# A change to a kernel

A Trainium2 kernel in raw Bass. Each change is traced through the code before it is run; then its result is given, and at the end why.

## The inputs

The reference program's inputs, by name, type and shape:

~~~text
L0_attn_x: float32 [2, 2048, 512]
L0_attn_Wq: float32 [512, 512]
L0_attn_Wkv: float32 [512, 128]
L0_attn_Wk: float32 [128, 512]
L0_attn_Wv: float32 [128, 512]
L0_attn_Wo: float32 [512, 512]
L0_ffn_gate_w: float32 [512, 32]
L0_ffn_w_gate: float32 [32, 512, 352]
L0_ffn_w_up: float32 [32, 512, 352]
L0_ffn_w_down: float32 [32, 352, 512]
L0_ffn_sw_gate: float32 [512, 704]
L0_ffn_sw_up: float32 [512, 704]
L0_ffn_sw_down: float32 [704, 512]
L1_attn_W_in: float32 [512, 1536]
L1_attn_b_in: float32 [1536]
L1_attn_W_out: float32 [512, 512]
L1_attn_b_out: float32 [512]
L1_attn_gamma: float32 [512]
L1_attn_beta: float32 [512]
L1_ffn_router_weight: float32 [8, 512]
L1_ffn_sh_gate: float32 [2048, 512]
L1_ffn_sh_up: float32 [2048, 512]
L1_ffn_sh_down: float32 [512, 2048]
L1_ffn_r_gate: float32 [256, 512]
L1_ffn_r_up: float32 [256, 512]
L1_ffn_r_down: float32 [512, 256]
~~~

## The kernel

This version passes the check below. Parts that the changes do not touch are left out, as marked.

~~~python
from contextlib import ExitStack
import concourse.bass as bass
import numpy as np
from concourse import mybir
ALU = mybir.AluOpType
ACT = mybir.ActivationFunctionType
AX = mybir.AxisListType
F32 = mybir.dt.float32
F32R = mybir.dt.float32r
I32 = mybir.dt.int32
U32 = mybir.dt.uint32
P = 128
D = 512
KC = D // P
B, S = 2, 2048
T = B * S
TILES = T // P
# ... lines 18 to 27 left out
E, TOPK, NG, TOPG, EPG = 32, 6, 4, 2, 8
# ... lines 29 to 34 left out
MINT = 4
MAXT = T * TOPK // P + E * MINT
NIDS = 4
IDROW = MAXT // NIDS
# ... lines 39 to 46 left out
def mask_table():
# ... lines 48 to 54 left out
    rows = [row(0, True), row(1, False), row(2, False), row(4, True)]
    return np.where(np.stack(rows), 0.0, NEG).astype(np.float32)
# ... lines 57 to 63 left out
    def sem(name):
        sems.append(nc.alloc_semaphore(name))
        return sems[-1]
    sb = lambda name, shape, dt=F32: ctx.enter_context(nc.sbuf_tensor(name, shape, dt))
# ... lines 68 to 71 left out
def mm3(pe, out, lhs, rhs, first, last, **kw):
    pe.matmul(out, lhs[0], rhs[1], start=first, stop=False, **kw)
# ... lines 74 to 76 left out
    def __init__(self, eng, sem, base=0):
        self.eng, self.sem, self.base, self.n = eng, sem, base, 0
# ... lines 79 to 83 left out
def at(ap, i):
    rest = " ".join("bcdefg"[:len(ap.shape) - 1])
    first = rest.split()[0]
    return ap[bass.ds(i, 1)].rearrange(f"a {rest} -> (a {first}) {' '.join(rest.split()[1:])}")
def rstd_chain(dve, c, mv, r, tmp):
# ... lines 89 to 94 left out
    c(dve.tensor_scalar(tmp[:, :], tmp[:, :], -0.5, 1.5, ALU.mult, ALU.add))
# ... lines 96 to 98 left out
def phase_front(nc, env):
    ctx, sb, ps, sem = scope(nc)
# ... lines 101 to 105 left out
    xn_v = env.xn_d[0:T, :].rearrange("(g j p) d -> g p j d", p=P, j=GT)
    v_v = env.v_d.rearrange("(g j p) d -> g p j d", p=P, j=GT)
    with ctx:
# ... lines 109 to 119 left out
        wg = [sb(f"f_wg{h}", [P, KC, E], F32R) for h in range(2)]
# ... lines 121 to 128 left out
        x_in = [sem(f"f_x_in{i}") for i in range(2)]
# ... lines 130 to 140 left out
        weights = [
# ... lines 142 to 145 left out
            (env.gate_w.rearrange("(c p) n -> p c n", p=P), wg, KC, E),
# ... lines 147 to 161 left out
        def _(sp):
# ... lines 163 to 166 left out
            for b in range(2):
                sp.dma_start(x_sb[b][:, :, :], x_v[b]).then_inc(x_in[b], 16)
            def group(g, b, tok, more):
                pick = (lambda d: d[g]) if isinstance(g, int) else (lambda d: at(d, g))
                sp.wait_ge(normed, g + 3)
                sp.dma_start(pick(xn_v), xn[b][:, :, :]).then_inc(xn_out[b], 16)
                if more:
                    sp.dma_start(x_sb[b][:, :, :], at(x_v, g + 2)).then_inc(x_in[b], 16)
# ... lines 175 to 185 left out
            with sp.Fori(0, GROUPS // 2 - 1) as gp:
                for b in range(2):
                    group(2 * gp + b, b, bass.ds((2 * gp + b) * G, G), True)
# ... lines 189 to 191 left out
        def _(pool):
# ... lines 193 to 196 left out
            with pool.Fori(0, GROUPS // 2) as gp:
                for b in range(2):
                    pool.wait_ge(xn_out[b], 16 * gp + 16)
                    pool.sem_inc(xn_free, 1)
                    pool.wait_ge(st_out[b], 112 * gp + 112)
                    pool.sem_inc(st_free, 1)
        @block.scalar
        def _(act):
# ... lines 205 to 220 left out
            with act.Fori(0, GROUPS // 2 - 1) as gp:
# ... lines 222 to 226 left out
        def _(dve):
            dve.sem_inc(normed, 2)
            dve.sem_inc(xn_free, 2)
            dve.sem_inc(st_free, 2)
            dve.sem_inc(lo_done, RING)
# ... lines 232 to 235 left out
            class Norm:
# ... lines 237 to 239 left out
                def stats(self, j):
                    if j == 0:
                        dve.wait_ge(x_in[self.b], 16 * self.gp + 16)
                    self.c(dve.bn_stats(st[:, j, :], x_sb[self.b][:, j, :]))
                def variance(self):
# ... lines 245 to 249 left out
                    dve.tensor_scalar(var[:, :], mv[:, :, 1], EPS, None, ALU.add).then_inc(var_ready, 1)
# ... lines 251 to 268 left out
            def lo(g, b, n=None):
                for j in range(ITEMS):
                    if j == 4:
                        dve.wait_ge(full, g * ITEMS + j + 1)
                        dve.tensor_copy(env.logits[:, bass.ds(g * GT, GT), :],
                                        psum(b, j)[:, 0:GT * E].rearrange("p (j e) -> p j e", e=E))\
# ... lines 275 to 294 left out
            with dve.Fori(0, GROUPS // 2 - 1) as gp:
# ... lines 296 to 300 left out
        def _(pe):
            pe.wait_ge(id_step, 2)
            pe.wait_ge(w_used, len(weights))
            with pe.Fori(0, GROUPS // 2) as gp:
                for b in range(2):
# ... lines 306 to 319 left out
                    for j in range(GT):
                        for c in range(KC):
                            ins = mm3(pe, o[:, j * E:(j + 1) * E], x2(c, slice(j * P, j * P + P)),
# ... lines 323 to 335 left out
                    pe.wait_ge(lo_done, g * ITEMS + 6 + RING)
                    for m in range(4):
                        o = out(10 + m)
                        ins = mm3(pe, o[:, :], [wk[h][:, 0, m * P:(m + 1) * P] for h in range(2)],
                                  [lat[h][:, :] for h in range(2)], True, True)
                        ins.then_inc(full, 1)
                    for j in range(GT):
                        o = out(14 + j)
                        ins = mm3(pe, o[:, :], [lat[h][:, j * P:(j + 1) * P] for h in range(2)],
                                  [wv[h][:, 0, :] for h in range(2)], True, True)
                        ins.then_inc(full, 1)
def phase_route(nc, env, first_loads, first_built, first_split):
    ctx, sb, ps, sem = scope(nc)
    TE = TILES * E
    with ctx:
        lc = sb("r_lc", [P, TILES, NG, EPG])
        gmax = sb("r_gmax", [P, TILES, NG])
        cmp = sb("r_cmp", [P, TILES, NG])
        rank = sb("r_rank", [P, TILES, NG])
        v8 = sb("r_v8", [P, TILES, 8])
        i8 = sb("r_i8", [P, TILES, 8], U32)
        i8f = sb("r_i8f", [P, TILES, 8])
        ex = sb("r_ex", [P, TILES, TOPK])
        wsum = sb("r_wsum", [P, TILES])
        eid = sb("r_eid", [P, E])
        hot = [sb(f"r_hot{k}", [P, TILES, E]) for k in range(TOPK)]
        hit = sb("r_hit", [P, TILES, E])
        before = sb("r_before", [P, P])
        ones = sb("r_ones", [P, P])
        one_row = sb("r_one_row", [P, TE])
        cnt = sb("r_cnt", [P, E, TILES])
        run = sb("r_run", [P, E, TILES])
        start = sb("r_start", [P, E])
        tot = sb("r_tot", [P, E])
        nt_i = sb("r_nt_i", [P, E], I32)
        nt_s = sb("r_nt_s", [P, E], I32)
        nt = sb("r_nt", [P, E])
        last = sb("r_last", [P, E])
        base = sb("r_base", [P, E])
        pos = sb("r_pos", [P, TILES, E])
# ... lines 376 to 381 stand in the diff
        pc = ps("r_pc", [P, 2, 512])
        dve_step, c_ready, e_in, e_out = sem("r_dve"), sem("r_c"), sem("r_e_in"), sem("r_e_out")
        hits, counted, zeroed = sem("r_hits"), sem("r_counted"), sem("r_zeroed")
        block = ctx.enter_context(nc.Block())
        te = lambda t: t.rearrange("p t e -> p (t e)")
        @block.gpsimd
        def _(pool):
            c = Chain(pool, c_ready)
            c(pool.iota(eid[:, :], [[1, E]], base=0, channel_multiplier=0,
                        allow_small_or_imprecise_dtypes=True))
            c(pool.iota(env.tokid[:, :], [[P, TILES]], base=0, channel_multiplier=1,
                        allow_small_or_imprecise_dtypes=True))
            c(pool.memset(ones[:, :], 1.0))
            c(pool.memset(one_row[:, :], 1.0))
            c(pool.memset(spare[:, :, 1], 0.0))
            c(pool.iota(spare[:, :, 0], [[1, P]], base=T, channel_multiplier=0,
                        allow_small_or_imprecise_dtypes=True))
            c(pool.memset(before[:, :], 1.0))
            c(pool.memset(zrow[:, :], 0.0))
            c.wait()
            c(pool.affine_select(out=before[:, :], in_=before[:, :], compare_op=ALU.is_gt, fill=0.0,
                                 base=0, pattern=[[1, P]], channel_multiplier=-1))
            first_built(pool)
        @block.sync
        def _(sp):
            first_loads(sp)
            sp.wait_ge(c_ready, 9)
            rows = env.ids_d.rearrange("(h r n) a -> h r (n a)", n=P, h=NIDS)
            for h in range(NIDS):
                sp.dma_start(rows[h], spare[:, :, :].rearrange("r n a -> r (n a)")).then_inc(zeroed, 16)
            sums = env.acc_d.rearrange("(i p) d -> p i d", p=P)
            for i in range(0, TILES + 1, 11):
                sp.dma_start(sums[:, i:i + 11, :], zrow[:, :].unsqueeze(1).to_broadcast([P, 11, D])).then_inc(zeroed, 16)
            sp.dma_start(env.xn_d[T:T + P, :], zrow[:, :]).then_inc(zeroed, 16)
            sp.wait_ge(zeroed, 16 * (NIDS + 4))
        @block.scalar
        def _(act):
            first_split(act)
            act.wait_ge(e_in, 1)
# ... lines 421 to 431 left out
        def _(dve):
            c = Chain(dve, dve_step)
            def do(ins):
                c(ins)
                c.wait()
# ... lines 437 to 440 left out
            for h in range(NG):
                for lo, hi, op in ((0, h, ALU.is_gt), (h + 1, NG, ALU.is_ge)):
# ... lines 443 to 447 left out
                    do(dve.tensor_tensor(rank[:, :, lo:hi], rank[:, :, lo:hi], cmp[:, :, lo:hi], ALU.add))
            do(dve.tensor_scalar(rank[:, :, :], rank[:, :, :], TOPG - 0.5, NEG, ALU.is_gt, ALU.mult))
            do(dve.tensor_tensor(lc[:, :, :, :], lc[:, :, :, :],
                                 rank[:, :, :].unsqueeze(3).to_broadcast([P, TILES, NG, EPG]), ALU.add))
            flat = lc[:, :, :, :].rearrange("p t g e -> p t (g e)")
            for t in range(TILES):
                c(dve.max(v8[:, t, :], flat[:, t, :]))
            c.wait()
            for t in range(TILES):
                ins = dve.max_index(i8[:, t, :], v8[:, t, :], flat[:, t, :])
                c(ins)
            c.wait()
            dve.sem_inc(e_in, 1)
            do(dve.tensor_copy(i8f[:, :, :], i8[:, :, :]))
            dve.wait_ge(c_ready, 9)
            for k in range(TOPK):
                c(dve.tensor_tensor(hot[k][:, :, :], i8f[:, :, k:k + 1].to_broadcast([P, TILES, E]),
                                    eid[:, :].unsqueeze(1).to_broadcast([P, TILES, E]), ALU.is_equal))
            c.wait()
            do(dve.tensor_tensor(hit[:, :, :], hot[0][:, :, :], hot[1][:, :, :], ALU.add))
            for k in range(2, TOPK):
                do(dve.tensor_tensor(hit[:, :, :], hit[:, :, :], hot[k][:, :, :], ALU.add))
            dve.sem_inc(hits, 1)
            dve.wait_ge(e_out, 1)
            do(dve.tensor_scalar(ex[:, :, :], ex[:, :, :], 1.0, None, ALU.add))
            do(dve.reciprocal(ex[:, :, :], ex[:, :, :]))
            do(dve.tensor_reduce(wsum[:, :], ex[:, :, :], AX.X, ALU.add))
            do(dve.reciprocal(wsum[:, :], wsum[:, :]))
            do(dve.tensor_tensor(env.wexp[:, :, :], ex[:, :, :],
                                 wsum[:, :].unsqueeze(2).to_broadcast([P, TILES, TOPK]), ALU.mult))
            dve.wait_ge(counted, 1)
            do(dve.tensor_copy(cnt[:, :, :].rearrange("p e t -> p t e"),
                               pc[:, :, :].rearrange("p h (t e) -> p (h t) e", e=E)))
            do(dve.tensor_tensor_scan(run[:, :, :].rearrange("p e t -> p (e t)"), one_row[:, :],
                                      cnt[:, :, :].rearrange("p e t -> p (e t)"), 0.0, ALU.mult, ALU.add))
            c(dve.memset(start[:, 0:1], 0.0))
            do(dve.tensor_copy(start[:, 1:E], run[:, 0:E - 1, TILES - 1]))
            do(dve.tensor_tensor(tot[:, :], run[:, :, TILES - 1], start[:, :], ALU.subtract))
            do(dve.tensor_scalar(nt_i[:, :], tot[:, :], float(P - 1), None, ALU.add))
            do(dve.tensor_scalar(nt_s[:, :], nt_i[:, :], 7, None, ALU.logical_shift_right))
            do(dve.tensor_scalar(nt[:, :], nt_s[:, :], float(MINT), None, ALU.max))
            do(dve.tensor_tensor_scan(last[:, :], one_row[:, 0:E], nt[:, :], 0.0, ALU.mult, ALU.add))
# ... lines 490 to 496 stand in the diff
            do(dve.tensor_tensor(pos[:, :, :].rearrange("p t e -> p e t"), run[:, :, :],
                                 base[:, :].unsqueeze(2).to_broadcast([P, E, TILES]), ALU.add))
            do(dve.tensor_tensor(te(pos[:, :, :]), te(pos[:, :, :]),
                                 pr[:, :, :].rearrange("p h n -> p (h n)"), ALU.add))
# ... lines 501 to 507 stand in the diff
    QR = 3
    N = TILES * NH
    HH = NH // 2
    GH = 4
    NGR = NH // GH
    KW = PERSIST + P
    W = 2 * P + PERSIST
    ST = 3 * HD
    LAG = 5
    SR = 3
    PR = 3
    TR = 8
    CH = (0, P + PERSIST)
    ON_ACT = (1, 3, 5)
    ON_DVE = tuple(p for p in range(HH) if p not in ON_ACT)
    with ctx:
        qs = [sb(f"a_q{i}", [ST, NH, P], F32R) for i in range(QR)]
        ks = sb("a_k", [ST, R, NH, KW], F32R)
        vb = [sb(f"a_v{i}", [P, NH, HD]) for i in range(R)]
        kp = sb("a_kp", [ST, B, NH, PERSIST], F32R)
        vd = sb("a_vd", [P, B, 2, HD])
        vp = [sb(f"a_vp{i}", [P, 2, HH, HD]) for i in range(B)]
        sel = sb("a_sel", [NH, NGR, GH, HD])
        mask = [sb(f"a_mask{i}", [P, W]) for i in range(4)]
        rl = [sb(f"a_rl{i}", [P, P]) for i in range(2)]
        wo = [sb(f"a_wo{h}", [P, KC, D], F32R) for h in range(2)]
        wraw = env.raw_gu0[:, :, :, :].rearrange("p c a m -> p (c a m)")[:, 0:KC * D].rearrange("p (c n) -> p c n", c=KC)
        k_once, v_once, mask_in, wo_in = sem("a_k_once"), sem("a_v_once"), sem("a_mask_in"), sem("a_wo_in")
        cleared, vp_low, pers_ready = sem("a_cleared"), sem("a_vp_low"), sem("a_pers_ready")
        raw_cleared = sem("a_raw_cleared")
        wo_hi, wo_split = sem("a_wo_hi"), sem("a_wo_split")
        q_in = [sem(f"a_q_in{i}") for i in range(QR)]
        kv_in = [sem(f"a_kv_in{i}") for i in range(R)]
        s_full, s_used, p_ready, pp_ready = sem("a_s_full"), sem("a_s_used"), sem("a_p_ready"), sem("a_pp_ready")
        pT_full, pT_act, pT_dve, pv_done = sem("a_pT_full"), sem("a_pT_act"), sem("a_pT_dve"), sem("a_pv_done")
        rl_ready, x_full, x_out, pers_done = sem("a_rl_ready"), sem("a_x_full"), sem("a_x_out"), sem("a_pers_done")
        spread_full, r_ready, o_ready = sem("a_spread_full"), sem("a_r_ready"), sem("a_o_ready")
        o_hi, o_split, y_full, y_ready = sem("a_o_hi"), sem("a_o_split"), sem("a_y_full"), sem("a_y_ready")
        y_out = [sem(f"a_y_out{i}") for i in range(2)]
# ... lines 547 to 634 left out
        slot6 = [sb(f"a_slot6{i}", [P, TOPK], I32) for i in range(2)]
# ... lines 636 to 664 left out
        def _(pool):
            def gather(u, half):
                pool.wait_ge(p_ready, u * NH + (half + 1) * HH)
                if u:
                    pool.wait_ge(x_full, u)
                pool.tensor_copy(pp[half][:, :].rearrange("p (h k) -> p h k", h=HH), pr[half][:, :, P:P + PERSIST])\
                    .then_inc(pp_ready, 1)
            def scatter(u, ks_):
                for k in ks_:
                    pool.indirect_dma_start(
                        env.ids_d, bass.IndirectOffsetOnAxis(ap=slot6[u % 2][:, k:k + 1].bitcast(U32), axis=0),
                        pair[u % 2][:, k, :], None).then_inc(scat[u % 2], 16)
            for u in range(TILES):
                gather(u, 0)
                if u >= 2:
                    pool.wait_ge(scat[u % 2], 16 * TOPK * (u // 2))
                pool.tensor_copy(slot6[u % 2][:, :], env.slot_i[:, u, :]).then_inc(copied, 1)
# ... lines 682 to 685 left out
                gather(u, 1)
# ... lines 687 to 861 left out
        def _(dve):
            dve.wait_ge(mask_in, 64)
            def top(s):
# ... lines 865 to 870 left out
                dve.tensor_tensor_reduce(out=sm[s % SR][:, :], in0=psS[s % SR][:, PERSIST:2 * KW], in1=m[:, :],
                                         scale=-SCALE, scalar=3.0e38, op0=ALU.add, op1=ALU.min,
# ... lines 873 to 884 left out
                    dve.wait_ge(x_full, u - 1)
                dve.reciprocal(rl[u % 2][:, 0:NH], rs[u % 2][:, :]).then_inc(rl_ready, 1)
            def divide(u):
                dve.wait_ge(pers_done, u + 1)
                dve.wait_ge(r_ready, u + 1)
                if u:
                    dve.wait_ge(o_split, u)
                dve.tensor_tensor(o[:, :, :], psO[:, :, :], rb[:, :, :], ALU.mult).then_inc(o_ready, 1)
            def out_lo(u):
                dve.wait_ge(o_hi, u + 1)
                dve.tensor_tensor(oT[1][:, :, :], o[:, :, :], f(oT[0][:, :, :]), ALU.subtract)\
                   .then_inc(o_split, 1)
            def finish(u):
                if u >= 2:
                    dve.wait_ge(y_out[u % 2], 16 * (u // 2))
                dve.wait_ge(y_full, u + 1)
                dve.tensor_copy(y[u % 2][:, :], psXY[:, :]).then_inc(y_ready, 1)
            dve.wait_ge(wo_hi, 1)
            dve.tensor_tensor(wo[1][:, :, :], wraw[:, :, :], f(wo[0][:, :, :]), ALU.subtract).then_inc(wo_split, 1)
            for s in range(SR):
                top(s)
            for s in STEPS:
                if s + SR < N:
                    top(s + SR)
                if (u := tile_of(s, X_AT - 3)) is not None:
                    invert(u)
                if s < N:
                    copy_out(s)
                if (u := tile_of(s, X_AT + 4)) is not None:
                    divide(u)
                if (u := tile_of(s, X_AT + 5)) is not None:
                    out_lo(u)
                if (u := tile_of(s, X_AT + 12)) is not None:
                    finish(u)
def phase_experts(nc, env):
    ctx, sb, ps, sem = scope(nc, (env.w0_in,))
    with ctx:
        raw_gu = [env.raw_gu0, sb("e_rawgu1", [P, KC, 2, M])]
        raw_d = [env.raw_d0, sb("e_rawd1", [P, MC, D])]
        pairs = [sb(f"t_ids{i}", [IDROW, P, 2]) for i in range(NIDS)]
        gu = [[sb(f"e_gu{i}{h}", [P, KC, 2, M], F32R) for h in range(2)] for i in range(2)]
        wd = [[sb(f"e_wd{i}{h}", [P, MC, D], F32R) for h in range(2)] for i in range(2)]
# ... lines 927 to 932 stand in the diff
        hv = sb("e_h", [P, M])
        hT = [sb(f"e_hT{h}", [P, MC, P], F32R) for h in range(2)]
        y = sb("e_y", [P, D])
        yw = sb("e_yw", [P, D])
        psX = ps("e_psX", [P, KC, P])
        psH = ps("e_psH", [P, MC, P])
        psG = ps("e_psG", [P, D])
        psU = ps("e_psU", [P, D])
        psY = ps("e_psY", [P, D])
        pt = ps("t_pt", [P, NIDS, 2, P])
        CR = 3
        done = lambda i: i + 1 + CR
        cleared, passed, begun = sem("e_cleared"), sem("e_passed"), sem("e_begun")
# ... lines 946 to 952 stand in the diff
        y_full, y_ready, y_free, y_out = sem("e_y_full"), sem("e_y_ready"), sem("e_y_free"), sem("e_y_out")
        ws_ready, to_ready, yw_ready = sem("e_ws_ready"), sem("e_to_ready"), sem("e_yw_ready")
        block = ctx.enter_context(nc.Block())
        def first_of(eng, e, most=MAXT, least=0):
            e = slice(e, e + 1) if isinstance(e, int) else bass.ds(e, 1)
            return eng.value_load(env.first[0:1, e], min_val=least, max_val=most)
        def experts(eng, begin, tile, split, load, finish):
            def one(e, half, b, start=None):
                first = isinstance(start, int)
                if start is None:
                    start = first_of(eng, e, MAXT - MINT)
                end = []
                begin(e)
                for j in range(3):
                    def part():
                        if j == 1:
                            end.append(first_of(eng, e + 1))
                        if not (isinstance(e, int) and e == E - 1):
                            split(e + 1, half + b, 1 - b, start, j)
                    tile(start + j, b, b if j == 2 else None if first else 1 - b, j, part)
                with eng.Fori(start + 3, end[0]) as i:
                    tile(i, b, b, 2, lambda: None)
                if not (isinstance(e, int) and e + 3 >= E):
                    load(e + 3, 1 - b)
                return end[0]
            load(0, 0)
            load(1, 1)
            for j in range(3):
                split(0, 0, 0, None, j)
            load(2, 0)
            one(0, 0, 0, 0)
            with eng.Fori(0, E // 2 - 2) as ep:
                end = one(2 * ep + 1, ep, 1)
                one(2 * ep + 2, ep + 1, 0, end)
            end = None
            for e in range(E - 3, E):
                end = one(e, e // 2, e % 2, end)
            finish(end, 1)
        nothing = lambda *_: None
        @block.gpsimd
        def _(pool):
# ... lines 994 to 1008 stand in the diff
                pool.tensor_copy(ws[:, :], env.wslot[:, one(i)]).then_inc(ws_ready, 1)
            def add(i):
                if not isinstance(i, int) or i:
                    pool.wait_ge(y_out, 16 * i)
                    pool.sem_inc(y_free, 1)
                pool.tensor_copy(to[:, :], env.ids[:, one(i)]).then_inc(to_ready, 1)
                pool.wait_ge(yw_ready, done(i))
                pool.wait_ge(to_ready, i + 1)
                pool.sem_inc(passed, 1)
                pool.indirect_dma_start(env.acc_d, bass.IndirectOffsetOnAxis(ap=to[:, :].bitcast(U32), axis=0),
# ... lines 1019 to 1030 stand in the diff
                add(end + k)
# ... lines 1032 to 1037 stand in the diff
            for h in range(NIDS):
                sp.dma_start(pairs[h][:, :, :].rearrange("r n a -> r (n a)"), rows[h]).then_inc(ids_in, 16)
            sp.wait_ge(cleared, 1)
            def part_of(e, b, part):
                wgt = lambda w: w[e] if isinstance(e, int) else at(w, e)
                if part < 2:
                    w = (env.w_gate, env.w_up)[part]
                    sp.dma_start(raw_gu[b][:, :, part, :], wgt(w).rearrange("(c p) m -> p c m", p=P)).then_inc(w_in[b], 16)
                else:
                    sp.dma_start(raw_d[b][:, 0:MC - 1, :],
                                 wgt(env.w_down)[0:2 * P, :].rearrange("(c p) n -> p c n", p=P)).then_inc(w_in[b], 16)
                    sp.dma_start(raw_d[b][0:MR, MC - 1, :], wgt(env.w_down)[2 * P:M, :]).then_inc(w_in[b], 16)
            def load(e, b):
                if isinstance(e, int) and e == 1:
                    for part in range(3):
                        part_of(e, b, part)
            def ahead(e, half, b, start, part):
                if start is None or isinstance(e, int) and e + 1 >= E:
                    return
                if part == 0:
                    sp.wait_ge(w_split, e)
                    sp.sem_inc(begun, 1)
                sp.wait_ge(xT_full, done(start + part))
                sp.sem_inc(begun, 1)
                part_of(e + 1, 1 - b, part)
            def tile(i, b, old, j, part):
                part()
            def finish(n, b):
                sp.dma_start(env.gu_raw0[:, :], env.wgu0[:, 0:2 * KC * P]).then_inc(env.gu0_in, 16)
                for h in range(2):
                    sp.dma_start(f(env.x0[h][:, :, :]), env.xT_d[h, 0]).then_inc(env.x0_in, 16)
            experts(sp, nothing, tile, ahead, load, finish)
        @block.tensor
        def _(pe):
            def turn_h(i):
                pe.wait_ge(h_ready, done(i))
                pe.wait_ge(hT_split, done(i - 1))
                for c in range(MC):
                    k = P if c < MC - 1 else MR
                    ins = pe.transpose(psH[0:k, c, :], hv[:, c * P:c * P + k], env.ident[:, :])
                ins.then_inc(hT_full, 1)
            def down(i, b):
                pe.wait_ge(hT_split, done(i))
                pe.wait_ge(y_ready, done(i - 1))
                for c in range(MC):
                    k = P if c < MC - 1 else MR
                    ins = mm3(pe, psY[:, :], [hT[h][0:k, c, :] for h in range(2)],
# ... lines 1085 to 1091 stand in the diff
                ins.then_inc(xT_full, 1)
                if old is not None:
                    down(i - 2, old)
                if old is not None or j:
                    turn_h(i - 1)
                part()
                pe.wait_ge(xT_split, done(i))
                pe.wait_ge(h_ready, done(i - 1))
                for a, dst in ((0, psG), (1, psU)):
                    for c in range(KC):
                        ins = mm3(pe, dst[:, 0:M], [xT[h][:, c, :] for h in range(2)],
                                  [gu[b][h][:, c, a, :] for h in range(2)], c == 0, c == KC - 1)
                ins.then_inc(gu_full, 1)
            def finish(n, b):
                down(n - 2, b)
                turn_h(n - 1)
                down(n - 1, b)
            pe.wait_ge(ids_in, 16 * NIDS)
            for h in range(NIDS):
                for a in range(2):
                    ins = pe.transpose(pt[:, h, a, 0:IDROW], pairs[h][:, :, a], env.ident[0:IDROW, 0:IDROW])
            ins.then_inc(ids_full, 1)
            experts(pe, lambda e: pe.wait_ge(w_split, e + 1), tile, nothing, nothing, finish)
        @block.scalar
        def _(act):
            def split(e, half, b, start, part):
                if part == 0:
                    act.wait_ge(w_in[b], 64 * (half + 1))
                if part < 2:
                    c = slice(2 * part, 2 * part + 2)
                    act.activation(gu[b][0][:, c, :, :], raw_gu[b][:, c, :, :], ACT.Copy).then_inc(w_hi, 1)
                else:
                    if start is not None:
                        act.wait_ge(y_full, done(start - 1))
                    act.activation(wd[b][0][:, :, :], raw_d[b][:, :, :], ACT.Copy).then_inc(w_hi, 1)
            def hi_h(i):
                act.wait_ge(y_full, done(i - 1))
                act.wait_ge(hT_full, done(i))
                act.activation(hT[0][:, :, :], psH[:, :, :], ACT.Copy).then_inc(hT_hi, 1)
            def weigh(i):
                act.wait_ge(y_free, done(i - 1))
                act.wait_ge(y_ready, done(i))
                act.wait_ge(ws_ready, done(i))
                act.activation(yw[:, :], y[:, :], ACT.Copy, scale=ws[:, 0:1]).then_inc(yw_ready, 1)
            def tile(i, b, old, j, part):
                act.wait_ge(gu_full, done(i - 1))
                act.wait_ge(xT_full, done(i))
# ... lines 1139 to 1144 left out
                act.wait_ge(gu_full, done(i))
                act.wait_ge(h_ready, done(i - 1))
# ... lines 1147 to 1153 left out
        def _(dve):
            for s in (xT_full, xT_hi, xT_split, gu_full, sg_ready, h_ready, hT_full, hT_hi, hT_split,
                      y_full, y_ready, y_free, ws_ready, yw_ready):
                dve.sem_inc(s, CR)
            dve.memset(psH[:, :, :], 0.0)
            def split(e, half, b, start, part):
                dve.wait_ge(w_hi, 3 * e + part + 1)
                if start is None and part == 2:
                    dve.wait_ge(ids_full, 1)
                    for h in range(NIDS):
                        cols = slice(h * IDROW, (h + 1) * IDROW)
                        dve.tensor_copy(env.ids[:, cols], pt[:, h, 0, 0:IDROW]).then_inc(listed, 1)
# ... lines 1166 to 1173 left out
            def lo_h(i):
                dve.wait_ge(hT_hi, done(i))
                dve.tensor_tensor(hT[1][:, :, :], psH[:, :, :], f(hT[0][:, :, :]), ALU.subtract).then_inc(hT_split, 1)
            def out(i):
                dve.wait_ge(yw_ready, done(i - 1))
                dve.wait_ge(y_full, done(i))
                dve.tensor_copy(y[:, :], psY[:, :]).then_inc(y_ready, 1)
            def tile(i, b, old, j, part):
                dve.wait_ge(xT_hi, done(i))
# ... lines 1183 to 1188 left out
                dve.wait_ge(sg_ready, done(i))
                dve.wait_ge(hT_full, done(i - 1))
# ... lines 1191 to 1196 left out
def phase_mix(nc, env):
    ctx, sb, ps, sem = scope(nc, (env.x0_in, env.gu0_in))
# ... lines 1199 to 1204 left out
    with ctx:
# ... lines 1206 to 1245 left out
        x2_in = [env.x0_in, sem("b_x2_in1")]
# ... lines 1247 to 1251 left out
        acc_in, s_loaded, x_in = sem("c_acc_in"), sem("c_s_in"), sem("c_x_in")
# ... lines 1253 to 1282 left out
        def tile_at(g, rel, first):
            j, rest = divmod(rel - first, 4)
            return GT * g + j if rest == 0 and 0 <= j < GT else None
        @block.sync
        def _(sp):
# ... lines 1288 to 1303 left out
            for g, k, after in steps():
                if g is not None:
# ... lines 1306 to 1319 left out
                    if g == 1 and k == 0:
                        sp.wait_ge(f_full, TURN + KC)
                        sp.wait_ge(i_split, KC)
                        sp.dma_start(x1[:, :, :], groups(env.x)[0]).then_inc(x_in, 16)
# ... lines 1324 to 1327 left out
                for n, rel in after:
# ... lines 1329 to 1332 left out
                    if n + 1 < GROUPS and rel == 15:
                        sp.wait_ge(x1_out, 16 * (n + 1))
                        sp.wait_ge(xn_ready, GT * (n + 1))
                        sp.dma_start(x1[:, :, :], groups(env.x)[n + 1]).then_inc(x_in, 16)
        @block.gpsimd
        def _(pool):
            def rotate(t):
# ... lines 1340 to 1352 left out
                pool.tensor_tensor(rc[:, :, :], rc[:, :, :], rs[:, :, :, :].rearrange("p a i o -> p a (i o)"), ALU.add)\
# ... lines 1354 to 1610 left out
        def _(dve):
# ... lines 1612 to 1634 left out
            def sums(g):
                dve.wait_ge(d_done, NB * (g + 1))
                dve.wait_ge(acc_in, 16 * (g + 1))
                for j in range(GT):
                    dve.tensor_tensor(acc[:, j, :], psY[j][:, :], acc[:, j, :], ALU.add).then_inc(summed, 1)
            def residual(t):
                g, j = divmod(t, GT)
                dve.wait_ge(g_ready, t + 1)
                if j == 0:
                    dve.wait_ge(s_loaded, 16 * (g + 1))
                    dve.wait_ge(x_in, 16 * (g + 1))
                c(dve.tensor_tensor(s_in[:, j, :], s_in[:, j, :], acc[:, j, :], ALU.mult))
                c.wait()
                dve.tensor_tensor(x1[:, j, :], s_in[:, j, :], x1[:, j, :], ALU.add).then_inc(x1_ready, 1)
                dve.wait_ge(x1_ready, t + 1)
                c(dve.bn_stats(st[:, j, :], x1[:, j, :]))
            def variance(g):
# ... lines 1652 to 1655 left out
                dve.tensor_scalar(var[:, :], mv[:, :, 1], EPS, None, ALU.add).then_inc(var_ready, 1)
            def newton(v, r, t):
# ... lines 1658 to 1663 left out
                c(dve.tensor_scalar(t, t, -0.5, 1.5, ALU.mult, ALU.add))
                c.wait()
                return dve.tensor_tensor(r, r, t, ALU.mult)
            def deviation(g):
# ... lines 1668 to 1676 left out
                dve.tensor_scalar(var2[:, :], var2[:, :], EPS, None, ALU.add).then_inc(var2_ready, 1)
# ... lines 1678 to 1684 left out
            def keys(t, a):
# ... lines 1686 to 1693 left out
                dve.scalar_tensor_tensor(kv[t % 2][:, a, :], psK[:, :], env.stat[:, t, 2:3], env.bkv[:, a, :],
                                         ALU.mult, ALU.add).then_inc(kv_ready, 1)
# ... lines 1696 to 1701 left out
            def weigh(total, factor, k):
                dve.wait_ge(w_in[k], 16)
                rows = w[k]
                if k == 0:
                    return c(dve.tensor_scalar(total, rows, factor[:, k:k + 1], None, ALU.mult))
                c.wait()
                return dve.scalar_tensor_tensor(total, rows, factor[:, k:k + 1], total, ALU.mult, ALU.add)
# ... lines 1709 to 1717 left out
            def fold(k):
# ... lines 1719 to 1723 left out
                if 5 <= k <= 8:
# ... lines 1725 to 1732 left out
                    else:
                        c.wait()
                        dve.tensor_tensor(tb[0:1], tb[0:1], brow, ALU.add).then_inc(tb_ready, 1)
# ... lines 1736 to 1787 left out
def phase_last(nc, env):
    ctx, sb, ps, sem = scope(nc)
# ... lines 1790 to 1793 left out
    with ctx:
# ... lines 1795 to 1818 left out
        rows = sb("m_rows", [TILES, P])
# ... lines 1820 to 1873 left out
        def _(sp):
# ... lines 1875 to 1896 left out
            for g, k, _ in steps():
# ... lines 1898 to 1919 left out
                if k == 36:
                    if g == 0:
                        sp.wait_ge(p_used, number["comb",] + 1)
                        sp.dma_start(env.comb_d, rows[:, :]).then_inc(comb_out, 16)
# ... lines 1924 to 2072 left out
        def _(dve):
            c = Chain(dve, step)
            def do(ins):
                c(ins)
                c.wait()
# ... lines 2078 to 2101 left out
            def similarity():
                do(dve.tensor_reduce(a[:, :, :], env.aparts[:, :, :].rearrange("p (b t) k -> p b k t", b=B), AX.X, ALU.add))
                do(dve.tensor_scalar(a[:, :, :], a[:, :, :], 0.5, 0.5, ALU.mult, ALU.add))
# ... lines 2105 to 2114 left out
            def combine():
                dve.wait_ge(exped, 1)
                do(dve.tensor_scalar(w0[:, :], e[:, :], 1.0, None, ALU.add))
                do(dve.reciprocal(w0[:, :], w0[:, :]))
                do(dve.tensor_tensor(e[:, :], e[:, :], w0[:, :], ALU.mult))
                dve.tensor_tensor(comb[:, :], e[:, :], w0[:, :], ALU.add).then_inc(combined, 1)
            def projected(u):
# ... lines 2122 to 2126 left out
                dve.scalar_tensor_tensor(res[:, j, :], bank(u)[:, :], env.stat[:, t, 2:3], cb[:, :], ALU.mult, ALU.add)\
# ... lines 2128 to 2130 left out
                dve.tensor_tensor(res[:, j, :], res[:, j, :], xn[t % 2][:, :], ALU.add).then_inc(xn_used, 1)
            def finish(t):
# ... lines 2133 to 2136 left out
                dve.tensor_tensor(res[:, j, :], res[:, j, :], x1[:, j, :], ALU.add).then_inc(res_ready, 1)
# ... lines 2138 to 2141 left out
            for g, k, before in steps():
# ... lines 2143 to 2160 left out
                    combine()
                if (u := use_at(g, k, "matrix")) is not None:
                    dve.wait_ge(m_hi, KC * u[1] + u[2] + 1)
                    dve.tensor_tensor(m2[1][:, u[2], :], bank(u)[:, :], f(m2[0][:, u[2], :]), ALU.subtract)\
                       .then_inc(p_used, 1)
                if (u := use_at(g, k, "bias")) is not None:
                    dve.wait_ge(p_full, number[u] + 1)
                    dve.tensor_copy(cb[:, :], bank(u)[:, :]).then_inc(p_used, 1)
                if (u := use_at(g, k, "comb")) is not None:
                    dve.wait_ge(p_full, number[u] + 1)
                    dve.tensor_copy(rows[:, :], bank(u)[0:TILES, 0:P]).then_inc(p_used, 1)
                if (u := use_at(g, k, "tile")) is not None:
                    projected(u)
def program(nc, env):
    dram = lambda name, shape, dt=F32: nc.dram_tensor(name, shape, dt, kind="Internal").ap()
    env.xn_d = dram("xn_d", [T + P, D])
    env.qk_d = dram("qk_d", [2, 2, D, T])
    env.v_d = dram("v_d", [T, NH * HD])
    env.xT_d = dram("xT_d", [2, GROUPS, P, KC, G])
    env.ids_d = dram("ids_d", [MAXT * P, 2])
    env.s_d = dram("s_d", [T, D])
    env.acc_d = dram("acc_d", [T + P, D])
    env.x1_d = dram("x1_d", [T, D])
    env.xT1_d = dram("xT1_d", [2, TILES, P, KC, P])
    env.wqT_d = dram("wqT_d", [P, KC, D + P])
    env.comb_d = dram("comb_d", [TILES, P])
    ctx = ExitStack()
    with ctx:
        sb = lambda name, shape, dt=F32: ctx.enter_context(nc.sbuf_tensor(name, shape, dt))
        env.ident = sb("ident", [P, P])
        env.stat = sb("stat", [P, TILES, 3])
        env.aparts = sb("aparts", [P, GROUPS, KC])
        env.logits1 = sb("logits1", [P, TILES, NROUTED])
        with ExitStack() as early:
            sbe = lambda name, shape, dt=F32: early.enter_context(nc.sbuf_tensor(name, shape, dt))
            env.x0 = [sbe(f"b_x0{h}", [P, KC, G], F32R) for h in range(2)]
            env.gu_raw0 = sbe("b_gu_raw0", [P, 2 * KC * P])
            env.x0_in, env.gu0_in = nc.alloc_semaphore("b_x2_in0"), nc.alloc_semaphore("b_gu_in0")
            with ExitStack() as routed:
# ... lines 2200 to 2206 stand in the diff
                env.tokid = sb0("tokid", [P, TILES])
                phase_front(nc, env)
                env.raw_gu0 = sb0("e_rawgu0", [P, KC, 2, M])
                env.raw_d0 = sb0("e_rawd0", [P, MC, D])
                env.w0_in = nc.alloc_semaphore("e_w_in0")
                phase_attend(nc, env)
                phase_experts(nc, env)
            with ExitStack() as similar:
                sb0 = lambda name, shape, dt=F32: similar.enter_context(nc.sbuf_tensor(name, shape, dt))
                env.wkv1 = [sb0(f"wkv1{h}", [P, KC, 2, D], F32R) for h in range(2)]
                env.bkv = sb0("bkv", [P, 2, D])
                phase_mix(nc, env)
        phase_last(nc, env)
_INS = ["x", "Wq", "Wkv", "Wk", "Wv", "Wo", "gate_w", "w_gate", "w_up", "w_down", "wgu0", "down0", "mask",
        "W_in", "b_in", "W_out", "b_out", "gamma", "beta", "router_w", "wgu1", "down1", "trig"]
def rotation_table():
    inv = (np.float32(1.0) / np.float32(10000.0) ** (np.arange(0, 2 * RH, 2, dtype=np.float32) / np.float32(2 * RH)))
    ang = np.arange(S, dtype=np.float32)[:, None] * inv.astype(np.float32)[None, :]
    cos, sin = np.cos(ang), np.sin(ang)
    tab = np.stack([np.repeat(cos, 2, 1), np.stack([-sin, sin], -1).reshape(S, 2 * RH)], 1)
    return np.tile(tab.reshape(BT, P, 2, 2 * RH), (B, 1, 1, 1)).astype(np.float32)
def kernel(**inputs):
    import concourse.bacc as bacc
    from concourse.bass_utils import run_bass_kernel_spmd
    a = {k: np.asarray(v) for k, v in inputs.items()}
    kcols = lambda w: w.reshape(KC, P, -1).transpose(1, 0, 2)
    laid = {
        "x": a["L0_attn_x"].reshape(T, D),
        "gate_w": a["L0_ffn_gate_w"],
        "wgu0": np.concatenate([np.stack([kcols(a["L0_ffn_sw_gate"]), kcols(a["L0_ffn_sw_up"])], 2)[..., m * P:(m + 1) * P]
                                .reshape(P, -1) for m in range(SHB)], 1),
        "down0": a["L0_ffn_sw_down"],
        "mask": mask_table(),
        "gamma": a["L1_attn_gamma"].reshape(KC, P).T,
        "beta": a["L1_attn_beta"].reshape(KC, P).T,
        "router_w": a["L1_ffn_router_weight"].T,
        "wgu1": np.stack([np.concatenate([a[f"L1_ffn_sh_{w}"], a[f"L1_ffn_r_{w}"]], 0).T
                          .reshape(KC, P, FB, P).transpose(2, 1, 0, 3) for w in ("gate", "up")], 3),
        "down1": np.concatenate([a["L1_ffn_sh_down"].T, a["L1_ffn_r_down"].T], 0),
# ... lines 2246 to 2254 left out
    env, arrays, aps = Env(), {}, {}
# ... lines 2256 to 2259 left out
    env.out = nc.dram_tensor("out", (T, D), F32, kind="ExternalOutput").ap()
    env.x, env.Wq, env.Wkv, env.Wk, env.Wv, env.Wo = (aps[n] for n in _INS[:6])
    env.gate_w, env.w_gate, env.w_up, env.w_down, env.wgu0, env.down0, env.mask = (aps[n] for n in _INS[6:13])
    env.W_in, env.b_in, env.W_out, env.b_out, env.gamma, env.beta = (aps[n] for n in _INS[13:19])
    env.router_w, env.wgu1, env.down1, env.trig = (aps[n] for n in _INS[19:])
# ... lines 2265 to 2267 left out
~~~

## The check

Each version is built for the chip and then run in the instruction-level simulator with its race detector on. The run must end, and the outputs must be finite and agree with the reference within bounds. A version can fail by a data race, a semaphore race, a deadlock, NaN or inf, wrong values, a read of memory that it has not written, or a refusal by the build. The simulator fills memory that was never written with NaN and refuses most reads of bytes that still belong to an earlier tile. The race detector takes semaphore waits and drains, with what follows from them, as order. Queue order serves between TensorE's matmuls and transposes, except in the row-tile case below; on another engine it does not order a compute instruction's write after an earlier compute instruction's read, whatever the distance. It also counts as data races, when nothing orders them, two engines on one PSUM bank and 32-partition quadrant, reads included; two matmuls from different row tiles of one tiling mode into one bank and quadrant; and two Pool instructions in which different Q7 cores both read or both write the same 16 partitions, the cores being counted from each operand's start partition. A wait on an engine's compute instruction covers its earlier compute instructions. Most reads of SBUF or PSUM bytes last written under another tensor's name are refused, padding included.

## Change 1, to the kernel above

~~~diff
--- before.py
+++ after.py
@@ -376,6 +376,7 @@
         prod = sb("r_prod", [P, TILES, E])
         slot = sb("r_slot", [P, TILES, TOPK])
         first_f = sb("r_first_f", [P, E + 2])
+        mid_i = sb("r_mid_i", [P, 1], I32)
         spare = sb("r_spare", [IDROW, P, 2])
         zrow = env.gu_raw0[:, 0:D]
         pr = ps("r_pr", [P, 2, 512])
@@ -490,7 +491,7 @@
             c(dve.memset(first_f[:, 0:1], 0.0))
             c(dve.tensor_copy(first_f[:, 1:E + 1], last[:, :]))
             do(dve.tensor_scalar(first_f[:, E + 1:E + 2], last[:, E - 1:E], -3.0, None, ALU.add))
-            c(dve.tensor_copy(env.first[:, :], first_f[:, :]))
+            c(dve.tensor_copy(env.first[:, 0:E + 2], first_f[:, :]))
             do(dve.tensor_scalar(base[:, :], first_f[:, 0:E], float(P), None, ALU.mult))
             do(dve.tensor_tensor(base[:, :], base[:, :], start[:, :], ALU.subtract))
             do(dve.tensor_tensor(run[:, :, :], run[:, :, :], cnt[:, :, :], ALU.subtract))
@@ -501,7 +502,10 @@
             for k in range(TOPK):
                 do(dve.tensor_tensor(prod[:, :, :], pos[:, :, :], hot[k][:, :, :], ALU.mult))
                 do(dve.tensor_reduce(slot[:, :, k], prod[:, :, :], AX.X, ALU.add))
-            do(dve.tensor_copy(env.slot_i[:, :, :], slot[:, :, :]))
+            c(dve.tensor_copy(env.slot_i[:, :, :], slot[:, :, :]))
+            do(dve.tensor_scalar(mid_i[:, :], first_f[:, E + 1:E + 2], -1.0, None, ALU.add))
+            c(dve.tensor_scalar(env.first[:, E + 2:E + 3], mid_i[:, :], 1, None, ALU.logical_shift_right))
+            do(dve.tensor_scalar(env.first[:, E + 3:E + 4], mid_i[:, :], 1, None, ALU.bitwise_and))
 def phase_attend(nc, env):
     ctx, sb, ps, sem = scope(nc)
     R = 4
@@ -927,6 +931,7 @@
         idx = sb("e_idx", [P, 1], I32)
         to = sb("e_to", [P, 1], I32)
         ws = sb("e_ws", [P, 1])
+        xs = [sb(f"e_xs{i}", [P, D]) for i in range(2)]
         xg = sb("e_xg", [P, D])
         xT = [sb(f"e_xT{h}", [P, KC, P], F32R) for h in range(2)]
         sg = sb("e_sg", [P, M])
@@ -946,7 +951,8 @@
         w_in = [env.w0_in, sem("e_w_in1")]
         ids_in, ids_full, listed = sem("t_ids_in"), sem("t_ids_full"), sem("t_listed")
         w_hi, w_split = sem("e_w_hi"), sem("e_w_split")
-        idx_ready, x_in = sem("e_idx_ready"), sem("e_x_in")
+        idx_ready, x0_in, xg_ready = sem("e_idx_ready"), sem("e_x0_in"), sem("e_xg_ready")
+        xs_in = [sem(f"e_xs_in{i}") for i in range(2)]
         xT_full, xT_hi, xT_split = sem("e_xT_full"), sem("e_xT_hi"), sem("e_xT_split")
         gu_full, sg_ready, h_ready = sem("e_gu_full"), sem("e_sg_ready"), sem("e_h_ready")
         hT_full, hT_hi, hT_split = sem("e_hT_full"), sem("e_hT_hi"), sem("e_hT_split")
@@ -994,15 +1000,22 @@
             pool.memset(raw_d[1][:, :, :], 0.0).then_inc(cleared, 1)
             end = first_of(pool, E + 1, MAXT - 3, E * MINT - 3)
             one = lambda i: slice(i, i + 1) if isinstance(i, int) else bass.ds(i, 1)
-            def gather(i):
-                pool.wait_ge(xT_full, done(i - 1))
-                pool.sem_inc(passed, 1)
+            def gather(i, rows, landed):
                 pool.tensor_copy(idx[:, :], env.ids[:, one(i)]).then_inc(idx_ready, 1)
                 pool.wait_ge(idx_ready, i + 1)
                 pool.sem_inc(passed, 1)
-                pool.indirect_dma_start(xg[:, :], None, env.xn_d,
+                pool.indirect_dma_start(rows[:, :], None, env.xn_d,
                                         bass.IndirectOffsetOnAxis(ap=idx[:, :].bitcast(U32), axis=0))\
-                    .then_inc(x_in, 16)
+                    .then_inc(landed, 16)
+            def pass_on(i, b, n):
+                pool.wait_ge(xs_in[b], 16 * n)
+                pool.sem_inc(passed, 1)
+                pool.wait_ge(xT_full, done(i - 1))
+                pool.sem_inc(passed, 1)
+                pool.tensor_copy(xg[:, :], xs[b][:, :]).then_inc(xg_ready, 1)
+                pool.wait_ge(xg_ready, i)
+                pool.sem_inc(passed, 1)
+                gather(i + 2, xs[b], xs_in[b])
             def weight(i):
                 pool.wait_ge(yw_ready, done(i - 1))
                 pool.sem_inc(passed, 1)
@@ -1019,12 +1032,25 @@
                                         yw[:, :], None, compute_op=ALU.add).then_inc(y_out, 16)
             pool.wait_ge(listed, 2 * NIDS)
             weight(0)
-            for i in range(4):
-                gather(i)
+            gather(0, xg, x0_in)
+            gather(1, xs[1], xs_in[1])
+            gather(2, xs[0], xs_in[0])
+            pairs_of = first_of(pool, E + 2, (MAXT - 8) // 2, (E * MINT - 4) // 2)
+            over = first_of(pool, E + 3, 1)
+            pass_on(1, 1, 1)
+            pass_on(2, 0, 1)
+            pass_on(3, 1, 2)
             add(0)
             weight(1)
-            with pool.Fori(1, end) as i:
-                gather(i + 3)
+            with pool.Fori(0, pairs_of) as r:
+                for b in range(2):
+                    i = 2 * r + 1 + b
+                    pass_on(i + 3, b, r + 2 + b)
+                    add(i)
+                    weight(i + 1)
+            with pool.Fori(0, over):
+                i = 2 * pairs_of + 1
+                pass_on(i + 3, 0, pairs_of + 2)
                 add(i)
                 weight(i + 1)
             for k in range(3):
@@ -1032,6 +1058,10 @@
                 if k < 2:
                     weight(end + k + 1)
             pool.wait_ge(y_out, 16 * end + 48)
+            pool.wait_ge(xs_in[0], 16 * (pairs_of + over) + 32)
+            pool.sem_inc(passed, 1)
+            pool.wait_ge(xs_in[1], 16 * pairs_of + 48)
+            pool.sem_inc(passed, 1)
         @block.sync
         def _(sp):
             rows = env.ids_d.rearrange("(h r n) a -> h r (n a)", n=P, h=NIDS)
@@ -1085,7 +1115,10 @@
                               [wd[b][h][0:k, c, :] for h in range(2)], c == 0, c == MC - 1)
                 ins.then_inc(y_full, 1)
             def tile(i, b, old, j, part):
-                pe.wait_ge(x_in, 16 * i + 16)
+                if isinstance(i, int) and i == 0:
+                    pe.wait_ge(x0_in, 16)
+                else:
+                    pe.wait_ge(xg_ready, i)
                 pe.wait_ge(xT_split, done(i - 1))
                 for c in range(KC):
                     ins = pe.transpose(psX[:, c, :], xg[:, c * P:(c + 1) * P], env.ident[:, :])
@@ -2200,7 +2233,7 @@
                 sb0 = lambda name, shape, dt=F32: routed.enter_context(nc.sbuf_tensor(name, shape, dt))
                 env.ids = sb0("ids", [P, MAXT], I32)
                 env.wslot = sb0("wslot", [P, MAXT])
-                env.first = sb0("first", [P, E + 2], I32)
+                env.first = sb0("first", [P, E + 4], I32)
                 env.logits = sb0("logits", [P, TILES, E])
                 env.slot_i = sb0("slot_i", [P, TILES, TOPK], I32)
                 env.wexp = sb0("wexp", [P, TILES, TOPK])
~~~

### Trace

1. The diff, hunk by hunk.
- a. New SBUF tile `mid_i` [P,1] I32.
- b. The copy into `env.first` is limited to columns 0:E+2.
- c. The `slot_i` copy loses its own wait. DVE adds `mid_i = first_f[E+1] - 1`, `first[E+2] = mid_i >> 1` and `first[E+3] = mid_i & 1`.
- d. Two staging buffers `xs[0..1]` [P,D] fp32.
- e. `x_in` is replaced by `x0_in`, `xg_ready` and `xs_in[0..1]`.
- f. `gather` takes a target and a semaphore and loses `wait_ge(xT_full, done(i-1))`. New `pass_on` copies `xs[b]` to `xg` on Pool and gathers tile i+2.
- g. New prologue, a pair loop of `pairs_of` trips, and a remainder loop of `over` trips.
- h. Final waits on `xs_in`.
- i. PE waits on `x0_in` for tile 0, otherwise on `xg_ready >= i`.
- j. `env.first` grows to E+4 columns.

2. Route arithmetic. `first_f[E+1]` is n-3 = end, where n is the total tile count. The old loop `Fori(1, end)` ran end-1 trips, and `mid_i` = end-1.
- With MAXT = 192+128 = 320 and n = 128: mid = 124, pairs = 62, which equals the minimum (128-4)//2.
- The given maximum is (320-8)//2 = 156. That allows mid ≤ 313, so n ≤ 317, while the bound on `end` allows n = 320.
- Per expert, max(ceil(c/128), 4) ≤ c/128 + 4, with equality only for an empty expert. A token picks six distinct experts, so at least six are non-empty. An expert with c ≥ 512 stays under c/128 + 1. Those with c < 512 hold little of the 192 tiles, so the large experts each give back 3 and n stays under 317.
- The shift I32→I32 has the form of the `nt_s` line. `bitwise_and` runs in raw-bit mode on I32, which the Trainium skill's page "DVE: scalar operands, raw-bit mode, write accounting and state across instructions" states is exact on the 32-bit lane.
- `first_f[E+1]` is written under `do`. `do(mid_i)` also covers the `slot_i` copy. The two readers of `mid_i` write different columns, and the last `do` covers both. All E+4 columns are written.

3. Gather counts. The prologue gathers tiles 0, 1 and 2. `pass_on(1..3)` gathers 3, 4 and 5. From tile 1 on, tile t uses `xs[t%2]`.
- Loop r=0, b=0: i=1, `pass_on(4,0,2)`. `xs[0]` has received tiles 2 and 4, so the count is 32.
- r=0, b=1: i=2, `pass_on(5,1,3)`. `xs[1]` has received 1, 3 and 5, so the count is 48.
- r=10, b=0: tile 24 is the 12th even gather, and n = 12.
- Remainder: tile 2p+4 is even, count p+2.
- Final waits: `xs[0]` gets 1 + 1 + p + over gathers, which is 16(p+over)+32. `xs[1]` gets 1 + 2 + p, which is 16p+48. Both match.
- Each `xs_in[b]` is waited to its full issued count before the next gather on it is issued, so only one DMA is in flight per semaphore.

4. The last tiles. The last `pass_on` is for i = end-1, tile end+2 = n-1. It gathers n+1, and the one before gathers n. `env.ids` has 320 columns, so n+1 ≤ 319 needs n ≤ 318, which step 2 gives. All columns are written by the four `cols` copies before `listed >= 2*NIDS`. Unused slots of `ids_d` hold `spare` ids T..T+127, and those rows of `xn_d` are written from `zrow`. The extra gathers are in bounds and read written bytes.

5. `xg`.
- Does the copy in `pass_on(i)` overwrite rows PE still transposes? `wait_ge(xT_full, done(i-1))` closes it.
- The DMA of tile 0 into `xg` is ordered before the copy in `pass_on(1)` through `x0_in`, then PE, then `xT_full >= done(0)`.
- PE reads after `xg_ready >= i`, and the copy of tile i is the i-th increment.
- PE's test `isinstance(i, int) and i == 0` holds only in `one(0,0,0,0)` with j = 0. Later starts are register values.
- Does increment i+1 of `xg_ready` race PE's wait for i? It follows `xT_full >= done(i)`, which follows that wait. Pool's own wait precedes it, with the marker `sem_inc(passed, 1)`.

6. `xs[b]`. The copy reads after `xs_in[b] >= 16n`. The gather of i+2 overwrites `xs[b]` after `wait_ge(xg_ready, i)`, which is that copy's completion. Both operands start at partition 0, so each Q7 core keeps its own 16 partitions.

7. `idx`, the single index tile. `pool.tensor_copy(idx, ...)` writes it and the indirect DMA reads it as its offset operand. In the old code, `gather(i)` began with `wait_ge(xT_full, done(i-1))`. That followed PE's wait on `x_in >= 16(i-1)+16`, so the previous gather had completed before `idx` was rewritten. That wait has left `gather`. What orders the rewrite now?
- Prologue: `gather(0, xg, x0_in)` issues the DMA reading `idx`. The next Pool instruction is `gather(1)`'s `tensor_copy(idx, ...)`. No wait on `x0_in`, and no drain, stands between them. The `idx_ready` wait comes after the write and covers only the copy.
- The same holds from `gather(1)` to `gather(2)`.
- Steady state: `pass_on(i)` gathers i+2 after waits on `xs_in[b]` (tile i), `xT_full` (tile i-1) and `xg_ready`. The previous gather is tile i+1 on `xs_in[1-b]`, which is first waited in `pass_on(i+1)`. `add(i-4)` waits on `y_out` and `yw_ready` for much older tiles. The wait on `to_ready` covers earlier Pool engine instructions, and in the prologue not even that intervenes.
- The check gives no queue order on Pool for a compute instruction's write after an earlier compute instruction's or DMA's read. The skill's page "GPSIMD Engine Reference" also states that consecutive Pool instructions are no barrier between Q7 cores, and that a pair of cores generates the descriptors.
- The passing code treats offset tiles the same way: `add` rewrites `to` only after `y_out >= 16*i`, and `slot6` is rewritten only after `scat`.
- The write to `idx` is therefore unordered against the earlier DMA's read of it.

8. Deadlock. The cross-engine waits in `pass_on(i)` that depend on compute are those of the old `gather(i)`, at the same place. `xs_in` depends only on DMAs Pool has already issued. No cycle is added.

9. Space. `xs` adds 4 KiB per partition in the expert phase. M and MC are left out, so the total cannot be formed.

10. Weighing. Counts, bounds, `xg` and `xs` are each closed by a printed wait. The one fault is the write-after-read on `idx`. It is present on every schedule and is met at `gather(1, xs[1], xs_in[1])` in the prologue, before any value could go wrong. A refusal at build, for space or for the register expressions, is possible but not shown by the printed lines. The forecast is a data race.

Verdict before the run: it fails with a data race (chance of passing: 13 in 100).

### Result

The version failed with a data race.

~~~text
RaceCondition: Single-core race (core 0)
WRITE(e_idx) without proper synchronization with prior op READ(e_idx) that updates e_x0_in to 16, but this WRITE only waited on e_x0_in >= 0 since its last clear or decrement (536 increments before that are not counted).
Prior Instruction I-12240 :  PL DMACopy out=[dt.float32@e_xg_set:[[512, 128], [1, 512]]] in=[dt.float32@xn_d_set:[[512, 4224], [1, 512]], dt.uint32@e_idx_set:[[1, 128], [1, 1]], R[Pool_last_index_12238]] queue=qPoolDynamic mode=Copy oob_is_err=True cce_op=AluOpType.bypass single_packet=False ant_dge_precooked=False  update:S[e_x0_in]+=16
Current Instruction I-12241 :  PL TensorCopy out=[dt.int32@e_idx_set:[[1, 128], [1, 1]]] in=[dt.int32@ids_set+1:[[320, 128], [1, 1]]]  update:S[e_idx_ready]++1
~~~

## Trying a fix

Step 7 found it: I-12240 is `gather(0)`'s DMA reading `e_idx`, I-12241 `gather(1)`'s copy, with `e_x0_in` waited only to 0. Each gather in flight needs its own index tile; one per `xs_in[b]`, plus one for tile 0, reuses `pass_on`'s wait and keeps the prefetch.

~~~diff
--- before.py
+++ after.py
@@ -929,5 +929,5 @@
         gu = [[sb(f"e_gu{i}{h}", [P, KC, 2, M], F32R) for h in range(2)] for i in range(2)]
         wd = [[sb(f"e_wd{i}{h}", [P, MC, D], F32R) for h in range(2)] for i in range(2)]
-        idx = sb("e_idx", [P, 1], I32)
+        idx = [sb(f"e_idx{i}", [P, 1], I32) for i in range(3)]
         to = sb("e_to", [P, 1], I32)
         ws = sb("e_ws", [P, 1])
@@ -1001,5 +1001,5 @@
             end = first_of(pool, E + 1, MAXT - 3, E * MINT - 3)
             one = lambda i: slice(i, i + 1) if isinstance(i, int) else bass.ds(i, 1)
-            def gather(i, rows, landed):
+            def gather(i, rows, landed, idx):
                 pool.tensor_copy(idx[:, :], env.ids[:, one(i)]).then_inc(idx_ready, 1)
                 pool.wait_ge(idx_ready, i + 1)
@@ -1016,5 +1016,5 @@
                 pool.wait_ge(xg_ready, i)
                 pool.sem_inc(passed, 1)
-                gather(i + 2, xs[b], xs_in[b])
+                gather(i + 2, xs[b], xs_in[b], idx[b])
             def weight(i):
                 pool.wait_ge(yw_ready, done(i - 1))
@@ -1033,7 +1033,7 @@
             pool.wait_ge(listed, 2 * NIDS)
             weight(0)
-            gather(0, xg, x0_in)
-            gather(1, xs[1], xs_in[1])
-            gather(2, xs[0], xs_in[0])
+            gather(0, xg, x0_in, idx[2])
+            gather(1, xs[1], xs_in[1], idx[1])
+            gather(2, xs[0], xs_in[0], idx[0])
             pairs_of = first_of(pool, E + 2, (MAXT - 8) // 2, (E * MINT - 4) // 2)
             over = first_of(pool, E + 3, 1)
~~~

Tile 0's index is written once. Each rewrite of `idx[b]` in `pass_on(i, b, n)` follows `xs_in[b] >= 16 * n`, the full count of the DMA that read it, so no index write meets an open read. The counts are untouched. Two small tiles are added, against a space total that cannot be formed. A second fault that stood behind the early race is possible, but the printed waits on `xs` and `xg` hold. Chance of passing: 84 in 100.

The patched version failed with a data race.

~~~text
RaceCondition: Single-core race (core 0)
WRITE(e_to) without proper synchronization with prior op READ(e_to) that updates e_y_out to 3296, but this WRITE only waited on e_y_out >= 3280 since its last clear or decrement (32 increments before that are not counted).
Prior Instruction I-12483 :  PL DMACopy out=[dt.float32@acc_d_set:[[512, 4224], [1, 512]]] in=[dt.float32@e_yw_set:[[512, 128], [1, 512]], dt.uint32@e_to_set:[[1, 128], [1, 1]], R[Pool_last_index_12481]] queue=qPoolDynamic mode=Copy oob_is_err=True cce_op=AluOpType.add single_packet=False ant_dge_precooked=False  update:S[e_y_out]+=16
Current Instruction I-12497 :  PL TensorCopy out=[dt.int32@e_to_set:[[1, 128], [1, 1]]] in=[dt.int32@ids_set:R[Pool_tmp_12500][[320, 128], [1, 1]]]  update:S[e_to_ready]++1
~~~

### A second try, on top of the first

The `e_idx` race is gone; one it hid now shows. I-12483 raises `e_y_out` to 3296 = 16·206, so it is the DMA of an `add(205)`. I-12497, the `to` copy of a later `add`, waited only for 3280 = 16·205, so its i is 205 again. That fits `end` = 205: mid 204, `pairs_of` 102, `over` 0. The remainder body, i = 2·102+1, evidently ran once for an empty `Fori(0, over)`, and the tail's `add(end)` repeated it. `MINT` gives the printed `Fori(start + 3, end[0])` at least one trip; `over` does not. The repair must avoid an empty loop. Rounding the tile total up to even adds at most one spare tile to the last expert, so the pair loop alone, always at least 62 trips, covers all.

~~~diff
--- before.py
+++ after.py
@@ -489,4 +489,7 @@
             do(dve.tensor_scalar(nt[:, :], nt_s[:, :], float(MINT), None, ALU.max))
             do(dve.tensor_tensor_scan(last[:, :], one_row[:, 0:E], nt[:, :], 0.0, ALU.mult, ALU.add))
+            do(dve.tensor_scalar(mid_i[:, :], last[:, E - 1:E], 1.0, None, ALU.add))
+            do(dve.tensor_scalar(mid_i[:, :], mid_i[:, :], 1, None, ALU.logical_shift_right))
+            do(dve.tensor_scalar(last[:, E - 1:E], mid_i[:, :], 2.0, None, ALU.mult))
             c(dve.memset(first_f[:, 0:1], 0.0))
             c(dve.tensor_copy(first_f[:, 1:E + 1], last[:, :]))
@@ -505,6 +508,5 @@
             c(dve.tensor_copy(env.slot_i[:, :, :], slot[:, :, :]))
             do(dve.tensor_scalar(mid_i[:, :], first_f[:, E + 1:E + 2], -1.0, None, ALU.add))
-            c(dve.tensor_scalar(env.first[:, E + 2:E + 3], mid_i[:, :], 1, None, ALU.logical_shift_right))
-            do(dve.tensor_scalar(env.first[:, E + 3:E + 4], mid_i[:, :], 1, None, ALU.bitwise_and))
+            do(dve.tensor_scalar(env.first[:, E + 2:E + 3], mid_i[:, :], 1, None, ALU.logical_shift_right))
 def phase_attend(nc, env):
     ctx, sb, ps, sem = scope(nc)
@@ -1037,5 +1039,4 @@
             gather(2, xs[0], xs_in[0], idx[0])
             pairs_of = first_of(pool, E + 2, (MAXT - 8) // 2, (E * MINT - 4) // 2)
-            over = first_of(pool, E + 3, 1)
             pass_on(1, 1, 1)
             pass_on(2, 0, 1)
@@ -1049,9 +1050,4 @@
                     add(i)
                     weight(i + 1)
-            with pool.Fori(0, over):
-                i = 2 * pairs_of + 1
-                pass_on(i + 3, 0, pairs_of + 2)
-                add(i)
-                weight(i + 1)
             for k in range(3):
                 add(end + k)
@@ -1059,5 +1055,5 @@
                     weight(end + k + 1)
             pool.wait_ge(y_out, 16 * end + 48)
-            pool.wait_ge(xs_in[0], 16 * (pairs_of + over) + 32)
+            pool.wait_ge(xs_in[0], 16 * pairs_of + 32)
             pool.sem_inc(passed, 1)
             pool.wait_ge(xs_in[1], 16 * pairs_of + 48)
@@ -2234,5 +2230,5 @@
                 env.ids = sb0("ids", [P, MAXT], I32)
                 env.wslot = sb0("wslot", [P, MAXT])
-                env.first = sb0("first", [P, E + 4], I32)
+                env.first = sb0("first", [P, E + 3], I32)
                 env.logits = sb0("logits", [P, TILES, E])
                 env.slot_i = sb0("slot_i", [P, TILES, TOPK], I32)
~~~

With an even total n, `end` = n-3 equals 2·`pairs_of`+1, so the pair loop ends at tile `end`-1 and the tail adds each remaining tile once. An added tile holds `spare` ids and weight zero, like the `MINT` padding. The final counts match 16p+32 and 16p+48. The new DVE lines follow the dtype forms of the `nt` lines, each under `do`. The in-place shift and a further hidden fault are the risks. Chance of passing: 83 in 100.

The patched version passed the check.

The run confirms that both races are gone in the simulator; the patched version was not run on a chip. The patch cures both: index tiles by real order, the repeated tile by dropping the remainder loop. It gives up the exact tile total when that is odd. By the second try's arithmetic, this run's total was 208, already even, so the rounding is unproven. Two index tiles with a Pool wait on `x0_in` before `gather(2)` would also serve.

## Why change 1 failed

The check's rule decides the first fault: on Pool, queue order does not order a compute instruction's write after an earlier compute instruction's or DMA's read, and a DMA's read of its offset tile ends only with the DMA's semaphore. In the passing kernel, `pool.wait_ge(xT_full, done(i - 1))` at the head of `gather` protected the index tile, because PE had waited for the previous gather's data.

The second fault is one of counting. A loop whose trip count is read at run time may have an empty range, and the counts of the second run bear out that its body was then entered once in the simulator; the code that `Fori` builds is not printed. The passing kernel's `Fori(1, end)` always had trips. The wait on `y_out` protects `to` only while each tile index is added once.

Harm on a chip from the first fault is likely but not settled (not run). The Trainium skill's "GPSIMD Engine Reference" says that consecutive Pool instructions are no barrier between cores and that a pair of cores builds the descriptors.

The trace in hindsight. Step 7 decided the first fault and named the exact pair. Step 10's "The one fault" is false: a second stood behind it. So is its claim that the counts are closed by a printed wait. Step 3 counted the remainder loop as `over` trips, zero included, and step 4 took `end-1` for the last `pass_on` of the loops. The second run contradicts both where `over` is 0.

Step 2 is false in "Those with c < 512 hold little of the 192 tiles": with three large experts, 29 small ones can hold just under 116. Its bound survives: at least three experts are large, so n < 320 - 9 = 311. Rounding up to even in the patched version therefore stays in bounds.

The result settles the build doubt of steps 9 and 10: the version built. Step 4 rested on left-out lines for the `listed` count and the order between phases. No failing run reported the steady-state index race; the patched version, with `idx[b]` beside `xs[b]`, passed the whole check.

To carry over. When a change lets indirect DMAs run further ahead or moves a wait out of the gather, check the offset tile as well as the destination. Each rewrite of it must be ordered after the completion of the last DMA that read it, in the prologue and in the loop. When a loop's trip count is read at run time, as with a remainder after pairs, check also what a count of zero does.
